# A change to a kernel

A Trainium2 kernel in Tile for eight cores. Each change is traced through the code before it is run; then its result is given, and at the end why.

## The inputs

From the reference program:

~~~python
kernel_name = 'mk_audio_tower_d1_tok_audfeat512_r4_236433'
~~~

The reference program's inputs, by name, type and shape, before any split over the cores:

~~~text
x: bfloat16 [16, 64, 750]
L0_tok_w1: bfloat16 [202, 808]
L0_tok_b1: bfloat16 [808]
L0_tok_w2: bfloat16 [808, 128]
L0_tok_b2: bfloat16 [128]
L0_attn_W_qkv: bfloat16 [128, 1536]
L0_attn_W_out: bfloat16 [512, 128]
L0_attn_b_out: bfloat16 [128]
L0_ffn_Wr: bfloat16 [128, 8]
L0_ffn_W1: bfloat16 [8, 128, 512]
L0_ffn_b1: bfloat16 [8, 512]
L0_ffn_W2: bfloat16 [8, 512, 128]
L0_ffn_b2: bfloat16 [8, 128]
~~~

## The kernel

This version passes the check below.

~~~python
import math
import ml_dtypes
import numpy as np
import concourse.bass as bass
from concourse import mybir
from concourse.kernels.custom_comms.mesh import tile_mesh_allgather_device
F32 = mybir.dt.float32
F16 = mybir.dt.float16
BF = mybir.dt.bfloat16
ALU = mybir.AluOpType
AF = mybir.ActivationFunctionType
AX = mybir.AxisListType.X
GROUPS = [list(range(8))]
TINY = 1e-9
KWAYS = 16
ROUNDS = 5
WARM = 4
FAR = 0.25
PASSES = 10
BRANCHERS = [mybir.EngineType.PE, mybir.EngineType.Activation, mybir.EngineType.DVE, mybir.EngineType.Pool, mybir.EngineType.SP]
def input_shard_spec():
    return {"x": (("core_a", "core_b", "hbm"), None, None)}
def _dft_table():
    n = np.arange(200)[:, None]
    k = np.arange(101)[None, :]
    ang = 2.0 * np.pi * ((n * k) % 200) / 200.0
    c, s = np.cos(ang), -np.sin(ang)
    s[:, 0] = 0.0
    s[:, 100] = 0.0
    full = np.stack([c, s], axis=1)
    hi = full.astype(np.float16)
    lo = (full - hi.astype(np.float64)).astype(np.float16)
    t = np.stack([hi, lo], axis=1).reshape(2, 100, 2, 2, 101)
    return np.ascontiguousarray(t.transpose(1, 0, 2, 3, 4))
def kernel(tc, ins, outs):
    nc = tc.nc
    out = outs[0]
    dft_d = nc.inline_tensor(_dft_table(), name="dft_const")
    id_d = nc.inline_tensor(np.eye(128, dtype=np.float32), name="ident_const")
    sel = np.zeros((128, 4, 128), np.float16)
    for p in range(128):
        m = (p % 64) // 2
        if m < 4:
            sel[p, m, :] = -1.0
    sel_d = nc.inline_tensor(sel, name="sel_const")
    small = np.zeros((128, 64), np.float32)
    small[:, 0] = np.arange(128) % 16 + 1
    small[:, 8:24] = np.arange(128)[:, None] % 16 == np.arange(16)[None, :]
    small[:, 24] = -0.5
    small[:, 25] = TINY
    small[:, 26] = math.e
    small[:, 27] = 0.5
    small[:, 30 : 30 + ROUNDS] = 2.0 / (KWAYS + 1.0) ** np.arange(1, ROUNDS + 1)
    small[:, 28] = np.arange(128) > 0
    small[:, 29] = np.arange(128) == 0
    zero_d = nc.inline_tensor(np.zeros((1, 4096), ml_dtypes.bfloat16), name="zero_const")
    small_d = nc.inline_tensor(small, name="small_const")
    ij = np.add.outer(np.arange(9), np.arange(9)).astype(np.float32)
    ij[0, 0] = 1e-30
    rec_d = nc.inline_tensor(np.tile((1.0 / ij).reshape(1, 81), (128, 1)).astype(np.float32), name="rec_const")
    with (
        tc.sbuf_pool(name="const", bufs=1) as cst,
        tc.sbuf_pool(name="work", bufs=2) as wk,
        tc.sbuf_pool(name="one", bufs=1) as one,
        tc.psum_pool(name="ps", bufs=1) as pp,
    ):
        def ps2(shape, dtype=F32):
            return pp.tile(shape, dtype, name="pwide", tag="pwide", bufs=2)
        def psr(shape, dtype=F32):
            return pp.tile(shape, dtype, name="prow", tag="prow", bufs=2)
        def ps1(shape, dtype=F32):
            return pp.tile(shape, dtype, name="pnarrow", tag="pnarrow", bufs=2)
        nc.scalar.preload_act_table_set("natural_log_exp_and_others")
        xt = one.tile([128, 800], BF, name="xt")
        nc.sync.dma_start(out=xt[:, 0:750], in_=ins["x"][:].rearrange("b c f -> (b c) f"))
        idf = cst.tile([128, 128], F32, name="idf")
        nc.scalar.dma_start(out=idf[:], in_=id_d[:, :])
        dft = cst.tile([100, 2, 2, 2, 101], F16, name="dft")
        nc.scalar.dma_start(out=dft[:], in_=dft_d[:])
        small = cst.tile([128, 64], F32, name="small")
        nc.scalar.dma_start(out=small[:], in_=small_d[:, :])
        w1t = cst.tile([102, 2, 808], BF, name="w1t")
        w1 = ins["L0_tok_w1"]
        nc.sync.dma_start(out=w1t[0:101, 0, :], in_=w1[0:101, :])
        nc.sync.dma_start(out=w1t[0:101, 1, :], in_=w1[101:202, :])
        nc.sync.dma_start(out=w1t[101:102, 0, :], in_=ins["L0_tok_b1"][:].unsqueeze(0))
        w2t = cst.tile([102, 8, 128], BF, name="w2t")
        nc.sync.dma_start(out=w2t[0:101, :, :], in_=ins["L0_tok_w2"][:].rearrange("(m p) d -> p m d", p=101))
        nc.sync.dma_start(out=w2t[101:102, 0, :], in_=ins["L0_tok_b2"][:].unsqueeze(0))
        wqkv = cst.tile([128, 1536], BF, name="wqkv")
        nc.sync.dma_start(out=wqkv[:], in_=ins["L0_attn_W_qkv"][:, :])
        wo = cst.tile([128, 4, 128], BF, name="wo")
        nc.sync.dma_start(out=wo[:], in_=ins["L0_attn_W_out"][:].rearrange("(m p) d -> p m d", p=128))
        rec = cst.tile([128, 81], F32, name="rec")
        nc.sync.dma_start(out=rec[:], in_=rec_d[:, :])
        sel = cst.tile([128, 4, 128], F16, name="sel")
        nc.sync.dma_start(out=sel[:], in_=sel_d[:])
        bout = cst.tile([128, 128], BF, name="bout")
        nc.sync.dma_start(out=bout[:], in_=ins["L0_attn_b_out"][:].partition_broadcast(128))
        wr = cst.tile([128, 8], BF, name="wr")
        nc.sync.dma_start(out=wr[:], in_=ins["L0_ffn_Wr"][:, :])
        wr0 = cst.tile([128, 8], BF, name="wr0")
        nc.sync.dma_start(out=wr0[:], in_=ins["L0_ffn_Wr"][0, :].partition_broadcast(128))
        fw1 = cst.tile([128, 8, 512], BF, name="fw1")
        nc.sync.dma_start(out=fw1[1:128], in_=ins["L0_ffn_W1"][:, 1:128, :].rearrange("e d f -> d e f"))
        nc.sync.dma_start(out=fw1[0:1], in_=ins["L0_ffn_b1"][:].unsqueeze(0))
        g1_0 = one.tile([128, 8, 4, 256], BF, name="g1_0")
        fw0 = g1_0[:, 0:4].rearrange("p a c t -> p (a c t)").rearrange("p (e f) -> p e f", e=8)
        nc.sync.dma_start(out=fw0[1:128], in_=ins["L0_ffn_W1"][:, 0, :].partition_broadcast(127))
        nc.sync.dma_start(out=fw0[0:1], in_=zero_d[:, :].rearrange("o (e f) -> o e f", e=8))
        fw2 = cst.tile([128, 8, 4, 128], BF, name="fw2")
        nc.sync.dma_start(out=fw2[:], in_=ins["L0_ffn_W2"][:].rearrange("e (p c) d -> p e c d", c=4))
        fb2 = cst.tile([8, 128], BF, name="fb2")
        nc.sync.dma_start(out=fb2[:], in_=ins["L0_ffn_b2"][:, :])
        nc.vector.memset(xt[:, 750:800], 0.0)
        ones_h = cst.tile([128, 128], F16, name="ones_h")
        nc.vector.memset(ones_h[:], 1.0)
        warm_in = cst.tile([128, 512], F16, name="warm_in")
        nc.vector.memset(warm_in[:], 1.0)
        def keep_warm(dst, n):
            for _ in range(n):
                nc.tensor.matmul(dst, ones_h[:], warm_in[:, 0 : dst.shape[1]], start=True, stop=True)
        idb = cst.tile([128, 128], BF, name="idb")
        nc.vector.tensor_copy(idb[:], idf[:])
        idh = cst.tile([128, 128], F16, name="idh")
        nc.vector.tensor_copy(idh[:], idf[:])
        featA = one.tile([102, 512], F16, name="featA")
        nc.gpsimd.memset(featA[:], 1.0)
        featB = one.tile([101, 512], F16, name="featB")
        h1T = one.tile([102, 8, 512], F16, name="h1T")
        nc.gpsimd.memset(h1T[:, 0, :], 1.0)
        ones_f = cst.tile([128, 128], F32, name="ones_f")
        nc.gpsimd.memset(ones_f[:], 1.0)
        t16 = [one.tile([128, 128], F16, name=f"t16_{u}") for u in range(4)]
        cnd = [one.tile([128, 8, 2, 9], F32, name=f"cnd_{u}") for u in range(4)]
        rst = cst.tile([128, 16, 9], F32, name="rst")
        nc.gpsimd.memset(rst[:], 1.0)
        nc.gpsimd.memset(rst[:, :, 0:1], 0.0)
        for u in range(4):
            nc.gpsimd.memset(t16[u][:], 0.0)
            nc.gpsimd.memset(cnd[u][:, :, 0, 0:1], -1.0)
            nc.gpsimd.memset(cnd[u][:, :, 1, 0:1], 0.0)
        nc.gpsimd.tensor_scalar_mul(w1t[0:101, 1, :], w1t[0:101, 1, :], -4.0)
        def ln_stats(src):
            st = wk.tile([128, 6], F32, name="st", tag="st", bufs=4)
            mv = wk.tile([128, 2], F32, name="mv", tag="mv", bufs=4)
            nc.vector.bn_stats(st[:], src)
            nc.vector.bn_aggr(mv[:], st[:])
            rs = wk.tile([128, 1], F32, name="rs", tag="rs", bufs=4)
            nc.gpsimd.tensor_scalar_add(rs[:], mv[:, 1:2], 1e-5)
            nc.gpsimd.tensor_tensor(rs[:], rs[:], small[:, 24:25], ALU.pow)
            return src, mv, rs
        def ln_apply(ln, dstT, room=False, ps=ps1):
            src, mv, rs = ln
            xn = wk.tile([128, 128], F16, name="xn", tag="xn", bufs=3)
            nc.vector.tensor_scalar(xn[:], src, mv[:, 0:1], rs[:], ALU.subtract, ALU.mult)
            pq = ps([128, 128], F16)
            nc.tensor.transpose(pq[:], xn[:], idh[:])
            if room:
                nc.scalar.activation(dstT, pq[:], AF.Identity, bias=small[:, 29:30], scale=small[:, 28:29])
            else:
                nc.scalar.copy(dstT, pq[:])
        hres = one.tile([128, 512], F32, name="hres")
        hatt = one.tile([128, 512], F32, name="hatt")
        far = one.tile([128, 32], F32, name="far")
        taus = one.tile([128, 32], F32, name="taus")
        xnT = one.tile([128, 512], F16, name="xnT")
        x2T = one.tile([128, 512], F16, name="x2T")
        wvT = cst.tile([128, 4, 128], BF, name="wvT")
        wvo = cst.tile([128, 2, 4, 128], F16, name="wvo")
        pdft, sqs, rs_, tt, qs = [], {}, {}, {}, {}
        def square(b):
            pd = pdft[b]
            sq = wk.tile([101, 2, 256], F32, name="sq", tag="sq")
            nc.scalar.activation(sq[:], pd[:], AF.Square, bias=small[0:101, 25:26])
            ss = wk.tile([101, 256], F32, name="ss", tag="pb")
            nc.vector.scalar_tensor_tensor(ss[:], sq[:, 0, :], 1e-18, sq[:, 1, :], ALU.max, ALU.add)
            lg = wk.tile([101, 256], F32, name="lg", tag="pa")
            nc.scalar.activation(lg[:], ss[:], AF.Ln)
            r = wk.tile([101, 256], F32, name="r", tag="r")
            nc.scalar.activation(r[:], lg[:], AF.Exp, scale=0.5)
            nc.gpsimd.tensor_copy(featA[0:101, b * 256 : b * 256 + 256], r[:])
            rs_[b] = r
        def half_angle(b):
            pd = pdft[b]
            den = wk.tile([101, 256], F32, name="den", tag="pd")
            ai = wk.tile([101, 256], F32, name="ai", tag="pc")
            nc.scalar.activation(ai[:], pd[:, 1, :], AF.Abs)
            nc.vector.tensor_tensor(den[:], ai[:], rs_[b][:], ALU.add)
            ld = wk.tile([101, 256], F32, name="ld", tag="pa")
            nc.scalar.activation(ld[:], den[:], AF.Ln)
            inv = wk.tile([101, 256], F32, name="inv", tag="pb")
            nc.scalar.activation(inv[:], ld[:], AF.Exp, scale=-1.0)
            return inv
        def tangent(b, inv):
            pd = pdft[b]
            t = wk.tile([101, 256], F32, name="t", tag="pd")
            nc.vector.scalar_tensor_tensor(t[:], pd[:, 0, :], TINY, inv[:], ALU.add, ALU.mult)
            q = wk.tile([101, 256], F32, name="q", tag="pc")
            nc.vector.tensor_scalar(q[:], pd[:, 1, :], 0.0, 0.5, ALU.is_ge, ALU.subtract)
            tt[b], qs[b] = t, q
        def angle(b):
            at = wk.tile([101, 256], F32, name="at", tag="pa")
            nc.scalar.activation(at[:], tt[b][:], AF.Arctan)
            nc.vector.scalar_tensor_tensor(featB[:, b * 256 : b * 256 + 256], at[:], math.pi / 4, qs[b][:], ALU.subtract, ALU.mult)
        def hidden(b, mh):
            cs = slice(b * 256, (b + 1) * 256)
            ph = ps2([101, 4, 256])
            for mm in range(4):
                ms = slice((mh * 4 + mm) * 101, (mh * 4 + mm + 1) * 101)
                nc.tensor.matmul(ph[:, mm, :], w1t[0:102, 0, ms], featA[:, cs], start=True, stop=False)
                nc.tensor.matmul(ph[:, mm, :], w1t[0:101, 1, ms], featB[:, cs], start=False, stop=True)
            nc.scalar.activation(h1T[0:101, mh * 4 : mh * 4 + 4, cs], ph[:], AF.Gelu)
        def embed(b):
            p2 = ps1([128, 2, 128])
            for t in range(2):
                ts_ = slice(b * 256 + t * 128, b * 256 + t * 128 + 128)
                for m in range(8):
                    k = 102 if m == 0 else 101
                    nc.tensor.matmul(p2[:, t, :], h1T[0:k, m, ts_], w2t[0:k, m, :], start=(m == 0), stop=(m == 7))
            return p2
        def norm1_stats(b, p2):
            lns = [ln_stats(p2[:, t, :]) for t in range(2)]
            nc.vector.tensor_tensor(
                hres[:, b * 256 : b * 256 + 256].rearrange("p (t d) -> p t d", t=2), p2[:],
                bout[:].unsqueeze(1).to_broadcast([128, 2, 128]), ALU.add)
            return lns
        def norm1(b, lns):
            for t in range(2):
                ln_apply(lns[t], xnT[:, b * 256 + t * 128 : b * 256 + t * 128 + 128], ps=psr)
        with tc.manual_schedule(engines={mybir.EngineType.PE, mybir.EngineType.DVE}):
            keep_warm(psr([128, 64])[:], 40)
            pt = ps1([100, 2, 4, 128], BF)
            for s in range(4):
                for kc in range(2):
                    nc.tensor.transpose(pt[:, kc, s, :], xt[:, s * 200 + kc * 100 : s * 200 + kc * 100 + 100], idb[:])
            xT = one.tile([100, 2, 2, 2, 64, 2], BF, name="xT")
            for b in range(2):
                for sh in range(2):
                    src = pt[:, :, 2 * sh : 2 * sh + 2, b * 64 : (b + 1) * 64]
                    dst = xT[:, :, b, :, :, sh]
                    if sh == 0:
                        nc.vector.tensor_copy(dst, src)
                    else:
                        nc.scalar.copy(dst, src)
            keep_warm(psr([128, 512])[:], 3)
            for b in range(2):
                pd = ps1([101, 2, 256])
                rhs = xT[:, :, b].rearrange("p k a c d -> p k (a c d)")
                for ri in range(2):
                    for i in range(4):
                        kc, hl = i // 2, i % 2
                        nc.tensor.matmul(pd[:, ri, :], dft[:, kc, hl, ri, :], rhs[:, kc, :], start=(i == 0), stop=(i == 3))
                pdft.append(pd)
            square(0)
            square(1)
            invs = [half_angle(0), half_angle(1)]
            keep_warm(psr([128, 512])[:], 9)
            pw = psr([128, 4, 128], BF)
            for m in range(4):
                nc.tensor.transpose(pw[:, m, :], wqkv[:, 1024 + m * 128 : 1152 + m * 128], idb[:])
            tangent(0, invs[0])
            nc.vector.tensor_copy(wvT[:], pw[:])
            tangent(1, invs[1])
            keep_warm(psr([128, 512])[:], 7)
            pv = ps2([128, 2, 4, 128])
            for m in range(4):
                for hf in range(2):
                    sl = slice(hf * 64, hf * 64 + 64)
                    nc.tensor.matmul(pv[:, hf, m, :], wvT[sl, m, :], wo[sl, m, :], start=True, stop=True)
            nc.vector.tensor_copy(wvo[:, 0], pv[:, 0])
            keep_warm(psr([128, 512])[:], 4)
            angle(0)
            angle(1)
            nc.vector.tensor_copy(wvo[:, 1], pv[:, 1])
            hidden(0, 0)
            hidden(0, 1)
            hidden(1, 0)
            hidden(1, 1)
            p2 = [embed(0), embed(1)]
            stats1 = [norm1_stats(b, p2[b]) for b in range(2)]
            norm1(0, stats1[0])
        w1u = cst.tile([128, 8, 512], F16, name="w1u")
        def fold(*es):
            for e in es:
                nc.gpsimd.tensor_tensor(w1u[:, e, :], fw1[:, e, :], fw0[:, e, :], ALU.subtract)
        ways_h = cst.tile([128, KWAYS], F16, name="ways_h")
        wrd = cst.tile([128, 8], F16, name="wrd")
        wrr = cst.tile([128, 128], F16, name="wrr")
        bnd = cst.tile([128, 1], F32, name="bnd")
        lgx = one.tile([128, 514], F32, name="lgx")
        def router_prep():
            nc.vector.tensor_copy(ways_h[:], small[:, 8 : 8 + KWAYS])
            nc.vector.tensor_tensor(wrd[:], wr[:], wr0[:], ALU.subtract)
            nc.vector.tensor_copy(wrr[:].rearrange("p (e k) -> p e k", k=16), wrd[:].unsqueeze(2).to_broadcast([128, 8, 16]))
            wsq = cst.tile([128, 8], F32, name="wsq")
            nc.vector.tensor_tensor(wsq[:], wr[:], wr[:], ALU.mult)
            wsr = cst.tile([128, 128], F32, name="wsr")
            nc.vector.tensor_copy(wsr[:].rearrange("p (e k) -> p e k", k=16), wsq[:].unsqueeze(2).to_broadcast([128, 8, 16]))
            return wsr
        def router_bound(wsr):
            pn = ps1([128, 1])
            nc.tensor.matmul(pn[:], wsr[:], ones_f[:, 0:1], start=True, stop=True)
            nc.vector.tensor_scalar(bnd[:], pn[:], 128.0 * 1.02, 1e-12, ALU.mult, ALU.add)
            nc.gpsimd.tensor_tensor(lgx[:, 512:513], bnd[:], small[:, 27:28], ALU.pow)
            nc.gpsimd.tensor_scalar_mul(lgx[:, 513:514], lgx[:, 512:513], -1.0)
        qT = one.tile([128, 4, 512], F16, name="qT")
        kT = one.tile([128, 4, 512], F16, name="kT")
        vp = one.tile([128, 2, 2, 8, 128], F16, name="vp")
        def att_qk(b):
            pq, pk = ps2([128, 4, 256]), ps2([128, 4, 256])
            for mp in range(2):
                for w0, p in ((0, pq), (512, pk)):
                    for m in (2 * mp, 2 * mp + 1):
                        nc.tensor.matmul(p[:, m, :], wqkv[:, w0 + m * 128 : w0 + m * 128 + 128], xnT[:, b * 256 : b * 256 + 256], start=True, stop=True)
            return pq, pk
        def att_qk_copy(b, pqk, k_engine):
            for mp in range(2):
                ms, cs = slice(2 * mp, 2 * mp + 2), slice(b * 256, b * 256 + 256)
                nc.scalar.mul(qT[:, ms, cs], pqk[0][:, ms], 0.125)
                if k_engine == "v":
                    nc.vector.tensor_copy(kT[:, ms, cs], pqk[1][:, ms])
                else:
                    nc.scalar.copy(kT[:, ms, cs], pqk[1][:, ms])
        def att_v(b):
            for t in range(2):
                pv = ps2([128, 8, 128])
                for hh in range(2):
                    nc.tensor.matmul(
                        pv[:, hh * 4 : hh * 4 + 4, :].rearrange("p a d -> p (a d)"),
                        xnT[:, b * 256 + t * 128 : b * 256 + t * 128 + 128],
                        wvo[:, hh].rearrange("p a d -> p (a d)"),
                        start=True, stop=True,
                    )
                nc.scalar.copy(vp[:, b, t], pv[:])
        class Unit:
            def __init__(self, u):
                self.u, self.b = u, u // 2
                self.c, self.t16 = cnd[u], t16[u]
                self.q, self.k = qT, kT
                self.pz = {}
            def cols(self):
                return self.queries()
            def keys(self, jt):
                return slice(self.b * 256 + jt * 128, self.b * 256 + jt * 128 + 128)
            def queries(self):
                return slice(self.u * 128, self.u * 128 + 128)
            def rows(self, r):
                mp, hf = r // 2, r % 2
                sl = slice(hf * 64, hf * 64 + 64)
                pz = psr([128, 2, 256])
                for mm in range(2):
                    m = mp * 2 + mm
                    nc.tensor.matmul(pz[:, mm, :], qT[sl, m, self.u * 128 : self.u * 128 + 128], kT[sl, m, self.b * 256 : self.b * 256 + 256], start=True, stop=True)
                self.pz[r] = pz
            def tops(self, r):
                mp, hf = r // 2, r % 2
                for mm in range(2):
                    g = hf * 4 + mp * 2 + mm
                    for a in range(2):
                        nc.vector.max(self.c[:, g, a, 1:9], self.pz[r][:, mm, a * 128 : a * 128 + 128])
            def cands(self):
                cum = wk.tile([128, 8, 2, 9], F32, name="cum", tag="cum")
                nc.vector.tensor_tensor_scan(
                    cum[:].rearrange("p g a i -> p (g a i)"), rst[:].rearrange("p g i -> p (g i)"),
                    self.c[:].rearrange("p g a i -> p (g a i)"), 0.0, ALU.mult, ALU.add)
                self.cb = wk.tile([128, 8, 81], F32, name="cb", tag="cb")
                cb4 = self.cb[:].rearrange("p g (i j) -> p g i j", j=9)
                nc.gpsimd.tensor_tensor(
                    cb4, cum[:, :, 0, :].unsqueeze(3).to_broadcast([128, 8, 9, 9]),
                    cum[:, :, 1, :].unsqueeze(2).to_broadcast([128, 8, 9, 9]), ALU.add)
                nc.gpsimd.tensor_tensor(self.cb[:], self.cb[:], rec[:].unsqueeze(1).to_broadcast([128, 8, 81]), ALU.mult)
            def start(self):
                self.tau = taus[:, self.u * 8 : self.u * 8 + 8]
                nc.vector.reduce_max(self.tau, self.cb[:], AX)
            def tau_rows(self, warm=0):
                self.tau_copy()
                self.tau_turn(warm)
            def tau_copy(self):
                view = self.t16[:].rearrange("p (h m l) -> p h m l", h=2, l=2)
                tv = self.tau.rearrange("p (h m) -> p h m", h=2)
                nc.vector.tensor_copy(view[:, :, 0:4, 0], tv)
                nc.vector.tensor_tensor(view[:, :, 0:4, 1], tv, view[:, :, 0:4, 0], ALU.subtract)
            def tau_turn(self, warm=0):
                ptau = ps1([128, 512])
                keep_warm(ptau[:, 128:512], warm)
                nc.tensor.matmul(ptau[:, 0:128], self.t16[:], idh[:], start=True, stop=True)
                self.tT = wk.tile([128, 128], F16, name="tT", tag="tT", bufs=4)
                nc.scalar.copy(self.tT[:], ptau[:, 0:128])
            def relu_pass(self, engines):
                self.aT = wk.tile([128, 2, 8, 128], F16, name="aT", tag="aT", bufs=3)
                for jt in range(2):
                    pz = ps2([128, 2, 4, 128])
                    for m in range(4):
                        for hf in range(2):
                            sl = slice(hf * 64, hf * 64 + 64)
                            nc.tensor.matmul(pz[:, hf, m, :], sel[sl, m, :], self.tT[sl, :], start=True, stop=False)
                        for hf in range(2):
                            sl = slice(hf * 64, hf * 64 + 64)
                            nc.tensor.matmul(pz[:, hf, m, :], self.k[sl, m, self.keys(jt)], self.q[sl, m, self.cols()], start=False, stop=True)
                    src = pz[:].rearrange("p h m i -> p (h m) i")
                    if engines[jt] == "a":
                        nc.scalar.activation(self.aT[:, jt], src, AF.Relu)
                    else:
                        nc.vector.tensor_scalar_max(self.aT[:, jt], src, 0.0)
            def marks(self):
                self.mk = wk.tile([128, 2, 8, 128], F16, name="mk", tag="mk")
                for jt in range(2):
                    nc.vector.tensor_single_scalar(self.mk[:, jt], self.aT[:, jt], 0.0, ALU.is_gt)
            def sums(self):
                self.psk = ps1([128, 2, 8])
                for w, src in ((0, self.aT), (1, self.mk)):
                    for g in range(8):
                        for jt in range(2):
                            nc.tensor.matmul(self.psk[:, w, g : g + 1], src[:, jt, g, :], ones_h[:, 0:1], start=(jt == 0), stop=(jt == 1))
            def newton(self, check=False):
                rk = wk.tile([128, 8], F32, name="rk", tag="rk")
                nc.vector.tensor_scalar_max(rk[:], self.psk[:, 1, :], 1.0)
                nc.vector.reciprocal(rk[:], rk[:])
                dl = wk.tile([128, 8], F32, name="dl", tag="dl")
                nc.vector.scalar_tensor_tensor(dl[:], self.psk[:, 0, :], -1.0, rk[:], ALU.add, ALU.mult)
                nc.vector.tensor_tensor(self.tau, self.tau, dl[:], ALU.add)
                if check:
                    nc.gpsimd.tensor_scalar_mul(rk[:], rk[:], FAR)
                    nc.gpsimd.tensor_tensor(far[:, self.u * 8 : self.u * 8 + 8], dl[:], rk[:], ALU.subtract)
            def values(self):
                self.po = ps1([128, 128])
                n = 0
                for jt in range(2):
                    for g in range(8):
                        nc.tensor.matmul(self.po[:], self.aT[:, jt, g, :], vp[:, self.b, jt, g, :], start=(n == 0), stop=(n == 15))
                        n += 1
            def norm(self):
                h = hatt[:, self.queries()]
                nc.vector.tensor_tensor(h, self.po[:], hres[:, self.queries()], ALU.add)
                self.ln = ln_stats(h)
            def finish(self):
                ln_apply(self.ln, x2T[:, self.queries()], True)
        class AnyUnit(Unit):
            def __init__(self, b, t):
                self.b, self.t, self.t16 = b, t, t16[0]
                self.tau = taus[:, bass.ds(b * 16 + t * 8, 8)]
                self.q = wk.tile([128, 4, 128], F16, name="qs", tag="qs")
                self.k = wk.tile([128, 4, 256], F16, name="ks", tag="ks")
                nc.scalar.copy(self.q[:], qT[:, :, self.queries()])
                nc.vector.tensor_copy(self.k[:], kT[:, :, bass.ds(b * 256, 256)])
            def keys(self, jt):
                return slice(jt * 128, jt * 128 + 128)
            def cols(self):
                return slice(0, 128)
            def queries(self):
                return bass.ds(self.b * 256 + self.t * 128, 128)
            def values(self):
                self.po = ps1([128, 128])
                for n in range(16):
                    jt, g = n // 8, n % 8
                    v = vp[:, bass.ds(self.b, 1), jt, g, :].rearrange("p o d -> p (o d)")
                    nc.tensor.matmul(self.po[:], self.aT[:, jt, g, :], v, start=(n == 0), stop=(n == 15))
        un = [Unit(u) for u in range(4)]
        ysb = one.tile([128, 8, 4, 128], BF, name="ysb")
        fw1v = w1u[:].rearrange("d e (p c) -> d e p c", c=4)
        g1 = [g1_0, {}]
        EARLY_UP, EARLY_DOWN = 4, 2
        def ffn_up(b, e):
            pf = ps2([128, 4, 256])
            for fc in range(4):
                nc.tensor.matmul(pf[:, fc, :], fw1v[:, e, :, fc], x2T[:, b * 256 : b * 256 + 256], start=True, stop=True)
            if b:
                g1[1][e] = wk.tile([128, 4, 256], BF, name="g1_1", tag="g1_1", bufs=5)
                dst = g1[1][e][:]
            else:
                dst = g1[0][:, e]
            nc.scalar.activation(dst, pf[:], AF.Gelu)
        def ffn_down(b, e, engine="a"):
            rest = ffn_down_begin(b, e)
            rest(engine)
        def ffn_down_begin(b, e):
            g = g1[1][e][:] if b else g1[0][:, e]
            py = psr([128, 2, 128])
            def token_tile(t):
                for fc in range(4):
                    nc.tensor.matmul(py[:, t, :], g[:, fc, t * 128 : t * 128 + 128], fw2[:, e, fc, :], start=(fc == 0), stop=(fc == 3))
            def rest(engine):
                token_tile(1)
                if engine:
                    down_copy(b, e, py, engine)
                return py
            token_tile(0)
            return rest
        def down_copy(b, e, py, engine):
            if engine == "a":
                nc.scalar.copy(ysb[:, e, b * 2 : b * 2 + 2], py[:])
            else:
                nc.vector.tensor_copy(ysb[:, e, b * 2 : b * 2 + 2], py[:])
        def logits(lo, hi):
            plr = ps1([128, hi - lo])
            nc.tensor.matmul(plr[:], wrr[:], x2T[:, lo:hi], start=True, stop=True)
            nc.vector.tensor_copy(lgx[:, lo:hi], plr[:])
        def at(u):
            return un[u] if 0 <= u < 4 else None
        with tc.manual_schedule(engines={mybir.EngineType.PE, mybir.EngineType.Activation, mybir.EngineType.DVE, mybir.EngineType.Pool}):
            pqk = att_qk(0)
            norm1(1, stats1[1])
            att_qk_copy(0, pqk, "v")
            for r in range(2):
                un[0].rows(r)
            un[0].tops(0)
            un[0].rows(2)
            un[0].tops(1)
            un[0].rows(3)
            att_qk_copy(1, att_qk(1), "a")
            un[0].tops(2)
            un[1].rows(0)
            un[0].tops(3)
            un[1].rows(1)
            un[0].cands()
            fold(0, 1, 2)
            att_v(0)
            un[1].tops(0)
            un[1].rows(2)
            un[1].tops(1)
            un[1].rows(3)
            att_v(1)
            un[1].tops(2)
            un[2].rows(0)
            isfar = one.tile([128, 32], F32, name="isfar")
            nfar = one.tile([128, 1], F32, name="nfar")
            anyfar = one.tile([1, 1], mybir.dt.int32, name="anyfar")
            def find_far():
                nc.vector.tensor_scalar(isfar[:], far[:], 0.0, None, ALU.is_gt, ALU.add, accum_out=nfar[:])
                pfar = ps1([1, 1])
                nc.tensor.matmul(pfar[:], nfar[:], ones_f[:, 0:1], start=True, stop=True)
                nc.vector.tensor_copy(anyfar[:], pfar[:])
            un[0].start()
            un[0].tau_rows(WARM)
            for w in range(4):
                A, B, G, C, D = at(w), at(w - 1), at(w - 2), at(w + 1), at(w + 2)
                A.relu_pass("aa")
                if w >= 2:
                    B.sums()
                    if w == 3:
                        un[0].finish()
                    B.newton(True)
                    B.tau_rows()
                    if C:
                        C.start()
                        C.tau_copy()
                    A.marks()
                    B.relu_pass("av")
                    if C:
                        C.tau_turn()
                    G.values()
                    G.norm()
                    if w == 2:
                        wsr = router_prep()
                    else:
                        router_bound(wsr)
                    continue
                if w == 0:
                    C.tops(3)
                    D.rows(1)
                    C.cands()
                    fold(3, 4)
                if B:
                    B.sums()
                if D:
                    D.tops(0)
                    D.rows(2)
                if B:
                    B.newton(True)
                    B.tau_rows()
                if D:
                    D.tops(1)
                    D.rows(3)
                A.marks()
                if B:
                    B.relu_pass("aa")
                D.tops(2)
                if w < 1:
                    un[3].rows(0)
                C.start()
                C.tau_rows(WARM)
                D.tops(3)
                if w < 1:
                    un[3].rows(1)
                D.cands()
                if w == 0:
                    fold(5, 6)
                if w == 1:
                    fold(7)
            un[3].sums()
            un[3].newton(True)
            un[3].tau_rows()
            un[1].finish()
            un[3].relu_pass("av")
            un[2].values()
            un[2].norm()
            ffn_up(0, 0)
            un[3].values()
            un[3].norm()
            ffn_up(0, 1)
            un[2].finish()
            find_far()
            ffn_up(0, 2)
            logits(0, 384)
            early = [ffn_down_begin(0, e)(None) for e in range(EARLY_DOWN)]
            flag = nc.values_load(anyfar[0:1, 0:1], engines=BRANCHERS, min_val=0, max_val=4096)
            un[3].finish()
            down_copy(0, 0, early[0], "v")
            logits(384, 512)
            down_copy(0, 1, early[1], "v")
            ffn_up(0, 3)
        with tc.If(flag > 0):
            with tc.For_i(0, 2, hint_engines=()) as lb, tc.For_i(0, 2, hint_engines=()) as lt_, tc.For_i(0, PASSES, hint_engines=()) as _:
                x = AnyUnit(lb, lt_)
                x.tau_rows()
                x.relu_pass("aa")
                x.marks()
                x.sums()
                x.newton()
                x.values()
                x.norm()
                x.finish()
            with tc.For_i(0, EARLY_UP, hint_engines=()) as e:
                pf = ps2([128, 4, 256])
                for fc in range(4):
                    nc.tensor.matmul(pf[:, fc, :], fw1v[:, bass.ds(e, 1), :, fc].rearrange("p o f -> p (o f)"), x2T[:, 0:256], start=True, stop=True)
                nc.scalar.activation(g1[0][:, bass.ds(e, 1)].rearrange("p o c t -> p (o c t)"), pf[:].rearrange("p c t -> p (c t)"), AF.Gelu)
            with tc.For_i(0, EARLY_DOWN, hint_engines=()) as e:
                py = psr([128, 2, 128])
                g = g1[0][:, bass.ds(e, 1)].rearrange("p o c t -> p (o c) t")
                for t in range(2):
                    for fc in range(4):
                        nc.tensor.matmul(py[:, t, :], g[:, fc, t * 128 : t * 128 + 128], fw2[:, bass.ds(e, 1), fc, :].rearrange("p o d -> p (o d)"), start=(fc == 0), stop=(fc == 3))
                nc.scalar.copy(ysb[:, bass.ds(e, 1), 0:2].rearrange("p o t d -> p (o t) d"), py[:])
            logits(0, 512)
        ex = one.tile([128, 514], F32, name="ex")
        with tc.collective(replica_groups=GROUPS, shared_outs=[ex[:]], sems=1) as cc:
            (recv,) = cc.sems
            inc = cc.remote_dma_broadcast_einops(ex[:], lgx[:], remote_sem=recv, rearrange="R (S k) t -> S (R k) t", sizes={"k": 16})
            cc.wait_inc(recv, inc, acquire=[ex[:]])
        lt = one.tile([128, 4, 8], F32, name="lt")
        mt = one.tile([128, 8], F32, name="mt")
        mr = one.tile([8, 1], F32, name="mr")
        md = one.tile([8, 8], F32, name="md")
        ed = one.tile([128, 4, 8], F32, name="ed")
        ms = one.tile([1, 16], F32, name="ms")
        ep = one.tile([128, 4, 8], F32, name="ep")
        def exp_begin(src, n):
            th_ = wk.tile([n, src.shape[1]], F32, name="th_", tag="th_")
            nc.scalar.activation(th_[:], src, AF.Tanh, scale=0.5)
            return th_
        def exp_end(dst, th_, n):
            dn = wk.tile([n, th_.shape[1]], F32, name="dn", tag="dn")
            nc.vector.tensor_scalar(dn[:], th_[:], -1.0, 1.0, ALU.mult, ALU.add)
            nc.vector.reciprocal(dn[:], dn[:])
            nc.vector.scalar_tensor_tensor(dst, th_[:], 1.0, dn[:], ALU.add, ALU.mult)
        sc = {}
        def token_logits():
            plt = ps1([128, 4, 8])
            for t in range(4):
                nc.tensor.matmul(plt[:, t, :], x2T[:, t * 128 : t * 128 + 128], wrd[:], start=True, stop=True)
            nc.vector.tensor_copy(lt[:], plt[:])
            nc.vector.reduce_max(mt[:], lt[:].rearrange("p t e -> p e t"), AX)
        def local_max():
            pm = ps1([8, 128])
            nc.tensor.transpose(pm[:], mt[:], idf[:])
            nc.vector.reduce_max(mr[:], pm[:], AX)
            nc.vector.tensor_scalar_mul(md[:], idf[0:8, 0:8], mr[:, 0:1])
        def numerators():
            pmb = ps1([128, 8])
            nc.tensor.matmul(pmb[:], ones_f[0:8, :], md[:], start=True, stop=True)
            nc.vector.tensor_tensor(ed[:], lt[:], pmb[:].unsqueeze(1).to_broadcast([128, 4, 8]), ALU.subtract)
            th_ = exp_begin(ed[:].rearrange("p t e -> p (t e)"), 128)
            nc.vector.tensor_copy(ms[:, 0:8], pmb[0:1, :])
            sc["local"] = th_
        def numerators_end():
            exp_end(ep[:].rearrange("p t e -> p (t e)"), sc["local"], 128)
        srch = {}
        def search_init():
            step = one.tile([128, ROUNDS], F32, name="step")
            nc.vector.tensor_scalar_mul(step[:], small[:, 30 : 30 + ROUNDS], ex[:, 512:513])
            th = wk.tile([128, 1], F32, name="th", tag="th")
            nc.vector.scalar_tensor_tensor(th[:], small[:, 0:1], step[:, 0:1], ex[:, 513:514], ALU.mult, ALU.add)
            srch.update(step=step, lo=ex[:, 513:514], th=th)
        def search_round(i, work, gap):
            step, lo = srch["step"], srch["lo"]
            jk = wk.tile([128, 512], F16, name="jk", tag="jk")
            ct = wk.tile([128, 1], F16, name="ct", tag="ct")
            with nc.allow_low_precision("counts up to 512 are exact in fp16"):
                nc.vector.tensor_scalar(jk[:], ex[:, 0:512], srch["th"][:, 0:1], None, ALU.is_ge, ALU.add, accum_out=ct[:])
            if i + 1 < ROUNDS:
                base = wk.tile([128, 1], F32, name="base", tag="base")
                nc.vector.scalar_tensor_tensor(base[:], small[:, 0:1], step[:, i + 1 : i + 2], lo, ALU.mult, ALU.add)
            gap()
            work()
            pc = ps1([128, KWAYS])
            nc.tensor.matmul(pc[:], ct[:, 0:1].to_broadcast([128, 128]), ways_h[:], start=True, stop=True)
            ge = wk.tile([128, KWAYS], F32, name="ge", tag="ge")
            ns = wk.tile([128, 1], F32, name="ns", tag="ns")
            nc.vector.tensor_scalar(ge[:], pc[:], 1023.5, None, ALU.is_ge, ALU.add, accum_out=ns[:])
            if i + 1 < ROUNDS:
                th = wk.tile([128, 1], F32, name="th", tag="th")
                nc.vector.scalar_tensor_tensor(th[:], ns[:], step[:, i : i + 1], base[:], ALU.mult, ALU.add)
                srch["th"] = th
            lo2 = wk.tile([128, 1], F32, name="lo", tag="lo")
            nc.vector.scalar_tensor_tensor(lo2[:], ns[:], step[:, i : i + 1], lo, ALU.mult, ALU.add)
            srch["lo"] = lo2[:]
        msg = one.tile([8, 16], F32, name="msg")
        def local_sums():
            sc["sums"] = ps1([1, 32])
            nc.tensor.matmul(sc["sums"][:], ones_f[:, 0:1], ep[:].rearrange("p t e -> p (t e)"), start=True, stop=True)
        def share_sums():
            nc.vector.reduce_sum(ms[:, 8:16], sc["sums"][:].rearrange("o (t e) -> o e t", e=8), AX)
            with tc.collective(replica_groups=GROUPS, shared_outs=[msg[:]], sems=1) as cc:
                (recv,) = cc.sems
                inc = cc.remote_dma_broadcast_einops(msg[:], ms[:], remote_sem=recv, repeat="R p c -> S (R p) c")
                cc.wait_inc(recv, inc, acquire=[msg[:]])
        ef = one.tile([128, 4, 8], F32, name="ef")
        gm = one.tile([8, 1], F32, name="gm")
        d = one.tile([8, 9], F32, name="d")
        sums8 = one.tile([8, 8], F32, name="sums8")
        pw_ = one.tile([8, 9], F32, name="pw_")
        sp = one.tile([8, 8], F32, name="sp")
        sm = one.tile([8, 1], F32, name="sm")
        md2 = one.tile([8, 8], F32, name="md2")
        def scale_turn():
            sc["pms"] = ps1([8, 2, 8])
            for i in range(2):
                nc.tensor.transpose(sc["pms"][:, i, :], msg[:, i * 8 : i * 8 + 8], idf[0:8, 0:8])
        def scale_exponents():
            pms = sc["pms"]
            nc.vector.reduce_max(gm[:], pms[:, 0, :], AX)
            nc.vector.tensor_scalar(d[:, 0:8], pms[:, 0, :], gm[:, 0:1], None, ALU.subtract)
            nc.vector.tensor_scalar(d[:, 8:9], mr[:], gm[:, 0:1], None, ALU.subtract)
            sc["th"] = exp_begin(d[:], 8)
            nc.vector.tensor_copy(sums8[:], pms[:, 1, :])
        def scale_total():
            exp_end(pw_[:], sc["th"], 8)
            nc.vector.tensor_tensor(sp[:], sums8[:], pw_[:, 0:8], ALU.mult)
        def scale_factors():
            nc.vector.reduce_sum(sm[:], sp[:], AX)
            nc.vector.reciprocal(sm[:], sm[:])
            nc.vector.tensor_scalar(md2[:], idf[0:8, 0:8], sm[:, 0:1], pw_[:, 8:9], ALU.mult, ALU.mult)
        def scale_numerators():
            pfb = ps1([128, 8])
            nc.tensor.matmul(pfb[:], ones_f[0:8, :], md2[:], start=True, stop=True)
            nc.vector.tensor_tensor(ef[:], ep[:], pfb[:].unsqueeze(1).to_broadcast([128, 4, 8]), ALU.mult)
        allt = one.tile([1, 8], F32, name="allt")
        def share_threshold():
            with tc.collective(replica_groups=GROUPS, shared_outs=[allt[:]], sems=1) as cc:
                (recv,) = cc.sems
                inc = cc.remote_dma_broadcast_einops(allt[:].rearrange("p (r c) -> p r c", c=1), srch["lo"][0:1, :], remote_sem=recv, repeat="R p c -> S p R c")
                cc.wait_inc(recv, inc, acquire=[allt[:]])
        wm = one.tile([128, 4, 8], F32, name="wm")
        wb = one.tile([128, 4, 8], F32, name="wb")
        wbh = one.tile([128, 4, 8], BF, name="wbh")
        wbT = one.tile([8, 4, 128], BF, name="wbT")
        mine = [one.tile([128, 2, 128], BF, name=f"mine{b}") for b in range(2)]
        every = [one.tile([128, 8, 256], BF, name=f"every{b}") for b in range(2)]
        dgs = {}
        def weights():
            pbt = ps1([128, 8])
            nc.tensor.matmul(pbt[:], ones_f[0:1, :], allt[:], start=True, stop=True)
            nc.vector.tensor_tensor(wm[:], lt[:], pbt[:].unsqueeze(1).to_broadcast([128, 4, 8]), ALU.is_ge)
            nc.vector.tensor_tensor(wb[:], wm[:], ef[:], ALU.mult)
            nc.vector.tensor_tensor(wbh[:], wm[:], ef[:], ALU.mult)
        def bias_weights():
            pbw = ps1([8, 4, 128], BF)
            for t in range(4):
                nc.tensor.transpose(pbw[:, t, :], wbh[:, t, :], idb[:])
            nc.scalar.copy(wbT[:], pbw[:])
        def diagonals(t):
            for e in (5, 0, 6, 1, 2, 7, 3, 4):
                dg = wk.tile([128, 128], BF, name="dg", tag="dg", bufs=32)
                if e == 5:
                    nc.gpsimd.tensor_scalar_mul(dg[:], idb[:], wb[:, t, e : e + 1])
                elif e > 5:
                    nc.scalar.mul(dg[:], idb[:], wb[:, t, e : e + 1])
                else:
                    nc.vector.tensor_scalar_mul(dg[:], idb[:], wb[:, t, e : e + 1])
                dgs[t, e] = dg
        def combine(b):
            pc2 = ps1([128, 2, 128])
            for t2 in range(2):
                t = b * 2 + t2
                for n, e in enumerate((0, 6, 1, 2, 7, 3, 4, 5)):
                    nc.tensor.matmul(pc2[:, t2, :], dgs[t, e][:], ysb[:, e, t, :], start=(n == 0), stop=False)
                nc.tensor.matmul(pc2[:, t2, :], wbT[:, t, :], fb2[:], start=False, stop=True)
            nc.vector.tensor_tensor(mine[b][:], pc2[:], hatt[:, b * 256 : b * 256 + 256].rearrange("p (t d) -> p t d", t=2), ALU.add)
        ups = [(0, e) for e in range(EARLY_UP, 8)] + [(1, e) for e in range(8)]
        downs = [(0, e) for e in range(EARLY_DOWN, 8)] + [(1, e) for e in range(8)]
        def up(n=1):
            for _ in range(n):
                ffn_up(*ups.pop(0))
        def down(engines):
            for engine in engines:
                ffn_down(*downs.pop(0), engine)
        halves = []
        def half_down():
            if halves:
                ffn_rest()
            else:
                halves.append(ffn_down_begin(*downs.pop(0)))
        def ffn_rest():
            if halves:
                halves.pop()("a")
        with tc.manual_schedule(engines={mybir.EngineType.PE, mybir.EngineType.Activation, mybir.EngineType.DVE}):
            token_logits()
            up()
            local_max()
            down("v")
            up()
            numerators()
            up()
            search_init()
            down("a")
            up()
            gaps = {0: numerators_end, 1: share_sums, 3: scale_exponents, 4: scale_total}
            for i in range(ROUNDS):
                search_round(i, ffn_rest, gaps.get(i, int))
                if i == 0:
                    local_sums()
                if i == 2:
                    scale_turn()
                if i == ROUNDS - 1:
                    share_threshold()
                    scale_factors()
                up()
                down("a")
                if i < ROUNDS - 1:
                    half_down()
            up()
            scale_numerators()
            down("a")
            up()
            down("a")
            up()
            weights()
            diagonals(0)
            down("a")
            bias_weights()
            diagonals(1)
            diagonals(2)
            combine(0)
            down("v" * len(downs))
            diagonals(3)
            combine(1)
        with tc.collective(replica_groups=GROUPS, shared_outs=[every[0][:], every[1][:]], sems=2) as cc:
            incs = []
            for b in range(2):
                incs.append(cc.remote_dma_broadcast_einops(
                    every[b][:], mine[b][:].rearrange("p t d -> p (t d)"), remote_sem=cc.sems[b], repeat="R p f -> S p R f"))
            for b in range(2):
                cc.wait_inc(cc.sems[b], incs[b], acquire=[every[b][:]])
        ov = out.rearrange("(r b) (p t) d -> p b r (t d)", r=8, b=2, t=2)
        for b in range(2):
            nc.sync.dma_start(out=ov[:, b, 0:4], in_=every[b][:, 0:4, :])
            nc.scalar.dma_start(out=ov[:, b, 4:8], in_=every[b][:, 4:8, :])
~~~

## The check

Each version is built for the chip and then run in the instruction-level simulator with its race detector on. The run must end, and the outputs must be finite and agree with the reference within bounds. A version can fail by a data race, a semaphore race, a deadlock, NaN or inf, wrong values, a read of memory that it has not written, or a refusal by the build. The simulator fills memory that was never written with NaN and refuses most reads of bytes that still belong to an earlier tile. Tile gives a tile its slot at its first write; tiles of one tag take their slots in the order in which the code first writes them, while other ready work may be reordered; a deadlock over slots is found when the kernel is built.

## Change 1, to the kernel above

~~~diff
--- before.py
+++ after.py
@@ -229,7 +229,7 @@
             for t in range(2):
                 ln_apply(lns[t], xnT[:, b * 256 + t * 128 : b * 256 + t * 128 + 128], ps=psr)
         with tc.manual_schedule(engines={mybir.EngineType.PE, mybir.EngineType.DVE}):
-            keep_warm(psr([128, 64])[:], 40)
+            keep_warm(psr([128, 64])[:], 72)
             pt = ps1([100, 2, 4, 128], BF)
             for s in range(4):
                 for kc in range(2):
@@ -460,17 +460,21 @@
         ysb = one.tile([128, 8, 4, 128], BF, name="ysb")
         fw1v = w1u[:].rearrange("d e (p c) -> d e p c", c=4)
         g1 = [g1_0, {}]
-        EARLY_UP, EARLY_DOWN = 4, 2
+        EARLY_UP, EARLY_DOWN = 5, 2
         def ffn_up(b, e):
+            ffn_up_begin(b, e)()
+        def ffn_up_begin(b, e):
             pf = ps2([128, 4, 256])
             for fc in range(4):
                 nc.tensor.matmul(pf[:, fc, :], fw1v[:, e, :, fc], x2T[:, b * 256 : b * 256 + 256], start=True, stop=True)
-            if b:
-                g1[1][e] = wk.tile([128, 4, 256], BF, name="g1_1", tag="g1_1", bufs=5)
-                dst = g1[1][e][:]
-            else:
-                dst = g1[0][:, e]
-            nc.scalar.activation(dst, pf[:], AF.Gelu)
+            def gelu():
+                if b:
+                    g1[1][e] = wk.tile([128, 4, 256], BF, name="g1_1", tag="g1_1", bufs=5)
+                    dst = g1[1][e][:]
+                else:
+                    dst = g1[0][:, e]
+                nc.scalar.activation(dst, pf[:], AF.Gelu)
+            return gelu
         def ffn_down(b, e, engine="a"):
             rest = ffn_down_begin(b, e)
             rest(engine)
@@ -603,13 +607,15 @@
             find_far()
             ffn_up(0, 2)
             logits(0, 384)
+            last = ffn_up_begin(0, 3)
             early = [ffn_down_begin(0, e)(None) for e in range(EARLY_DOWN)]
             flag = nc.values_load(anyfar[0:1, 0:1], engines=BRANCHERS, min_val=0, max_val=4096)
             un[3].finish()
             down_copy(0, 0, early[0], "v")
             logits(384, 512)
             down_copy(0, 1, early[1], "v")
-            ffn_up(0, 3)
+            last()
+            ffn_up(0, 4)
         with tc.If(flag > 0):
             with tc.For_i(0, 2, hint_engines=()) as lb, tc.For_i(0, 2, hint_engines=()) as lt_, tc.For_i(0, PASSES, hint_engines=()) as _:
                 x = AnyUnit(lb, lt_)
@@ -814,7 +820,7 @@
             numerators()
             up()
             search_init()
-            down("a")
+            down("v")
             up()
             gaps = {0: numerators_end, 1: share_sums, 3: scale_exponents, 4: scale_total}
             for i in range(ROUNDS):
@@ -828,14 +834,12 @@
                     scale_factors()
                 up()
                 down("a")
-                if i < ROUNDS - 1:
+                if i < 2:
+                    up()
+                elif i < ROUNDS - 1:
                     half_down()
-            up()
             scale_numerators()
-            down("a")
-            up()
-            down("a")
-            up()
+            down("vavv")
             weights()
             diagonals(0)
             down("a")
~~~

### Trace

1. The diff, hunk by hunk.
 - Hunk 1: `keep_warm(psr([128, 64])[:], 40)` becomes 72 repeats; one `prow` tile.
 - Hunk 2: `EARLY_UP` 4 to 5; `ffn_up` is split into matmuls (`pwide`) and a deferred `gelu()` that creates the `g1_1` tile (tag `g1_1`, `bufs=5`).
 - Hunk 3: `ffn_up_begin(0, 3)` moves ahead of the early downs; `last()` and a new `ffn_up(0, 4)` follow `down_copy(0, 1, ...)`.
 - Hunk 4: the second early `down("a")` becomes `down("v")`, a `ysb` copy on VectorE instead of ScalarE.
 - Hunk 5: rounds 0 and 1 call `up()` instead of `half_down()`; the tail's three `up()` and two `down("a")` become `down("vavv")`.

2. Hunk 1. Each repeat is a `start=True, stop=True` matmul on one `[128, 64]` fp32 output, from `ones_h` and `warm_in`, both memset first. The result is never read, and TensorE writes land in issue order. Thirty-two more repeats change only time.

3. Hunk 2, operands. `gelu()` reads `pf`, written by the four matmuls, and writes `g1[0][:, e]` or a fresh `g1_1` tile. Does a closure see the wrong `b`, `e` or `pf`? Each call to `ffn_up_begin` has its own locals, so no. ScalarE may read PSUM and write BF16 to SBUF. `pf` is 4×256×4 = 4096 bytes per partition, two banks, as before.

4. Hunk 3. Which `pwide` slots are live? (0,0), (0,1) and (0,2) are each followed by their Gelu on ScalarE. `ffn_up_begin(0, 3)` takes the slot of (0,1), and that slot is held until `last()`. Between the two stand the early downs (`prow`), `un[3].finish()` (`pnarrow`) and `logits` (`pnarrow`), none asking for `pwide`. `ffn_up(0, 4)` comes after and takes the slot of (0,2), whose Gelu is earlier on ScalarE. No cycle forms here.

 Is `x2T[:, 0:256]` final for these? It holds units 0 and 1, whose `finish()` calls are already issued. `g1_0[:, 4]` lies outside `fw0`, which covers `g1_0[:, 0:4]`. Inside the `If`, `tc.For_i(0, EARLY_UP)` now redoes five experts, matching what ran early. The two lists follow: `ups` begins at (0,5) and has 3 + 8 = 11 entries; `downs` begins at (0,2) and has 6 + 8 = 14.

5. Hunks 4 and 5, counts. Calls of `up()`: four before the rounds, two each in rounds 0 and 1, one each in rounds 2, 3 and 4: 4 + 4 + 3 = 11. Calls that take a down: two before the rounds, one per round (5), two halves (rounds 2 and 3), four in `"vavv"`, one after `diagonals(0)`: 2 + 5 + 2 + 4 + 1 = 14. Both lists empty exactly, and `down("v" * len(downs))` then does nothing. No pop from an empty list.

6. The order by hand.
 - Before the rounds: up (0,5); down (0,2); up (0,6); up (0,7); down (0,3); up (1,0).
 - Round 0: up (1,1); down (0,4); up (1,2).
 - Round 1: up (1,3); down (0,5); up (1,4).
 - Round 2: up (1,5); down (0,6) "a"; first half of (0,7).
 - Round 3: second half of (0,7) with its "a" copy; up (1,6); down (1,0) "a"; first half of (1,1).
 - Round 4: second half of (1,1); up (1,7); down (1,2).
 - Tail: (1,3) to (1,6), then (1,7).
 Every down follows its up, so no `g1` value is read before its Gelu in program order.

7. Slots of `g1_1`. `wk.tile([128, 4, 256], BF, name="g1_1", tag="g1_1", bufs=5)` gives five slots. The Gelus of (1,0) to (1,4) fill all five by the end of round 1. The Gelu of (1,5), in round 2, is the sixth first write and needs the slot of (1,0). That slot is released only after the matmuls of down (1,0) have read it, and those stand in round 3. In the earlier version down (1,0) was in round 2 and the sixth up came after the rounds, so the tag never had to look ahead.

8. Can TensorE reach down (1,0) while ScalarE is held at Gelu (1,5)? The block is `tc.manual_schedule(engines={PE, Activation, DVE})`, so each engine keeps the written order. The ScalarE order from round 2 is: Gelu (1,5), copy of (0,6), Tanh of `scale_exponents`, copy of (0,7), Gelu (1,6), copy of (1,0).

 On TensorE: up (1,5) matmuls run into a `pwide` slot that is not freed; down (0,6) runs into a `prow` slot; the first half of (0,7) runs into the other. In round 3 the second half of (0,7) needs no new tile. The `pc` matmul needs `ct`, which VectorE produces ahead of the gap. Up (1,6) takes the second `pwide` slot, freed by Gelu (1,4), which is before the held one.

9. Then down (1,0): `py = psr([128, 2, 128])`, tag `prow`, `bufs=2`. One slot holds the `py` of (0,6), the other that of (0,7). Both are emptied by `nc.scalar.copy(ysb[:, e, b * 2 : b * 2 + 2], py[:])` on ScalarE, and both copies stand behind Gelu (1,5). No other code in these rounds frees a `prow` slot.

 The ring closes: Gelu (1,5) waits for the matmuls of down (1,0); those wait for the `prow` slot of (0,6); that waits for the ScalarE copy of (0,6); the copy waits in queue behind Gelu (1,5). The Trainium skill's queue facts agree that ScalarE is strict FIFO, so nothing overtakes it on the engine either.

10. Could another engine break it? The copy of (0,6) is "a" from `down("a")` and that of (0,7) "a" from `halves.pop()("a")`; both are pinned to ScalarE. The `"v"` of hunk 4 applies to (0,3) only. The two `prow` slots are the whole tag, so no spare remains.

11. Remaining places. In `"vavv"` and the final `down("a")`, `prow` slots alternate behind earlier copies, harmless in themselves. `scale_numerators`, `weights` and `bias_weights` use `pnarrow` as before, and their values do not depend on the moved FFN work.

12. Weighing. The single fault is the slot cycle between `g1_1` and `prow`, and it needs no particular timing: the orders are fixed by the manual schedule. Since slots are handed out during scheduling, the build should find the cycle before any value is computed. Forecast: a deadlock over slots, first met at the Gelu of (1,5) in round 2.

Verdict before the run: it deadlocks (chance of passing: 3 in 100).

### Result

The version deadlocked.

~~~text
concourse.bass_interp.DeadlockException: Deadlock detected!
Tile g1_1_1842 (needed by I-1843, InstActivation from kernel.py::476) is waiting for a slot of tag 'g1_1' (without tag= or offset=, a tile's tag is its name) of pool 'work' (bufs=5); all of that tag's slots are held by g1_1_1731, g1_1_1758, g1_1_1775, g1_1_1801, g1_1_1818.
Tile prow_1891 (needed by I-1892, InstMatmult from kernel.py::486) is waiting for a slot of tag 'prow' (without tag= or offset=, a tile's tag is its name) of pool 'ps' (bufs=2); all of that tag's slots are held by prow_1844, prow_1854.
If the tiles on a line above must be live at the same time, raise bufs= for their tag or give some of them another tag.
Core 0, ins I-1853, InstTensorCopy from kernel.py::496 deadlocked waiting for instruction I-1843, InstActivation from kernel.py::476 to start in instruction I-1853
Core 0, ins I-1868, InstActivation from kernel.py::657 deadlocked waiting for instruction I-1853, InstTensorCopy from kernel.py::496 to start in instruction I-1868
Core 0, ins I-1874, InstTensorCopy from kernel.py::496 deadlocked waiting for instruction I-1868, InstActivation from kernel.py::657 to start in instruction I-1874
Core 0, ins I-1890, InstActivation from kernel.py::476 deadlocked waiting for instruction I-1843, InstActivation from kernel.py::476 to start in instruction I-1890
Core 0, ins I-1890, InstActivation from kernel.py::476 deadlocked waiting for instruction I-1874, InstTensorCopy from kernel.py::496 to start in instruction I-1890
Core 0, ins I-1893, InstMatmult from kernel.py::486 deadlocked waiting for instruction I-1892, InstMatmult from kernel.py::486 to start in instruction I-1893
Core 0, ins I-1894, InstMatmult from kernel.py::486 deadlocked waiting for instruction I-1893, InstMatmult from kernel.py::486 to start in instruction I-1894
Core 0, ins I-1897, InstMatmult from kernel.py::486 deadlocked waiting for instruction I-1896, Ins
~~~

## Trying a fix

Steps 7 to 9 found it: g1_1_1842 is the sixth g1_1 tile, and I-1843 its Gelu of (1,5). prow_1891, first written by I-1892, is down (1,0). prow_1844 and prow_1854 await copies I-1853 and I-1874. The message is cut at I-1896. One more g1_1 slot opens the ring.

~~~diff
--- before.py
+++ after.py
@@ -470,5 +470,5 @@
             def gelu():
                 if b:
-                    g1[1][e] = wk.tile([128, 4, 256], BF, name="g1_1", tag="g1_1", bufs=5)
+                    g1[1][e] = wk.tile([128, 4, 256], BF, name="g1_1", tag="g1_1", bufs=6)
                     dst = g1[1][e][:]
                 else:
~~~

Gelu (1,5) takes the sixth slot, so the copies of (0,6) and (0,7) follow. Gelu (1,6) still waits for down (1,0), but that down now finds the prow slot of (0,6) free. Gelu (1,7) needs (1,1), whose second half precedes it. The slot adds 2048 bytes per partition to roughly 191 KiB by hand count, under about 208 KiB. The space total and an unseen later fault are the remaining risks. Chance of passing: 88 in 100.

The patched version passed the check.

The pass confirms that a sixth slot opens the ring and that its 2048 bytes per partition fit; the version was not run on a chip. The patch cures the fault for the check and keeps every part of the change, giving up only that space. Gelu (1,6) still waits for down (1,0), and Gelu (1,7) for (1,1). The run does not confirm the hand count of 191 KiB, and tests no hunk alone.

## Why change 1 failed

The deciding rule, stated in the message, is that a tile waits until a slot of its tag is free. In the kernel before the change, downs (1,0) to (1,4) were all written before up (1,5), so five slots sufficed. The change writes seven group-1 Gelus, (1,0) to (1,6), ahead of the first group-1 down. With six slots only the last of them waits, and by then both `prow` copies stand ahead of it on ScalarE.

On a chip. The build stops while the instructions are being ordered, so no program exists and nothing reaches a chip.

The trace in hindsight. Steps 7 to 9 decided it, and the message confirms them. Recounted: 11 ups, 14 downs, the per-round order and 4096 bytes for `pf` all hold. Step 12 expected the build to find the cycle, as it did. The patched version's pass also agrees with steps 2 and 4 on the 72 repeats, the held `pf` of (0,3) and `EARLY_UP` of 5: in that run none of them fails, though none was tested alone, and it is not shown whether the `If` arm was entered. No step rested on left-out lines.

To carry over. When producers are moved ahead of consumers under a fixed engine order, count the live tiles of the buffered tag at each new tile's first write, that tile included. If they exceed `bufs`, check whether the last use that frees a slot depends, through data, another tag's slots or engine order, on work queued behind the stalled producer.
